# A change to a kernel

A Trainium2 kernel in raw Bass. Each change is traced through the code before it is run; then its result is given, and at the end why.

## The inputs

From the reference program:

~~~python
kernel_name = 'mk_decoder_postln_d1_seqx_r8_24f122'
~~~

The reference program's inputs, by name, type and shape:

~~~text
x: float32 [16, 128, 256]
ctx_512: float32 [16, 128, 64]
L0_attn_Wqkv_w: float32 [288, 256]
L0_attn_Wqkv_b: float32 [288]
L0_attn_out_w: float32 [256, 256]
L0_attn_out_b: float32 [256]
L0_ffn_gate_w: float32 [256, 8]
L0_ffn_base_gate_up: float32 [256, 1024]
L0_ffn_base_down: float32 [512, 256]
L0_ffn_expert_gate_up: float32 [8, 256, 1024]
L0_ffn_expert_down: float32 [8, 512, 256]
~~~

## The kernel

This version passes the check below. Parts that the changes do not touch are left out, as marked.

~~~python
from contextlib import ExitStack
import numpy as np
import concourse.bass as bass
from concourse import mybir
F32 = mybir.dt.float32
F32R = mybir.dt.float32r
BF16 = mybir.dt.bfloat16
ALU = mybir.AluOpType
ACT = mybir.ActivationFunctionType
AX = mybir.AxisListType
B, S, D = 16, 128, 256
HEADS, HD = 16, 16
XKV, XG, XD = 8, 4, 8
INNER, EXPERTS = 512, 8
P = 128
QKV = D + 2 * HD
EPS = 1e-5
MASKED = -1e30
SCALE_S = float(HD) ** -0.5
SCALE_X = float(XD) ** -0.5
GROUP = 512
GROUPS = B * S // GROUP
# ... lines 23 to 42 stand in the diff
MISC_USE = {
    "s_qkv": [("s_qkv_read", 1, 1)],
    "s_turn": [("s_q_read", 2, 1), ("s_q_read", 2, 2), ("s_k_read", 1, 1)],
    "s_shift": [("s_shift_read", 1, 1)],
    "s_out": [("s_out_read", 2, None)],
    "s_proj": [("s_ctx_read", 1, 1)],
    "s_res": [("s_res_read", 1, 1)],
    "c_turn": [("c_q_read", 2, 1), ("c_q_read", 2, 2)],
    "c_shift": [("c_shift_read", 1, 1)],
# ... lines 52 to 64 stand in the diff
    @property
    def exists(self):
        return 0 <= self.off < B if self.i is None else self.off >= 0
def wait(eng, sem, seq, per=1, upto=None):
    assert seq.i is None or seq.exists
    if seq.exists:
        eng.wait_ge(sem, seq.at(per, per if upto is None else upto))
class Ring:
    def __init__(self, slots, uses):
        self.slots, self.uses = slots, uses
        assert 2 * len(uses) % slots == 0
    def _at(self, stage, unit, part):
        return next(n for n, u in enumerate(self.uses) if u[:3] == (stage, unit, part))
    def slot(self, stage, unit, seq, part=0):
        n = self._at(stage, unit, part)
        return ((seq.off - self.uses[n][3]) * len(self.uses) + n) % self.slots
    def wait_free(self, eng, sems, stage, unit, seq, part=0):
        n = self._at(stage, unit, part)
        at = (seq.off - self.uses[n][3]) * len(self.uses) + n
        while True:
            at -= self.slots
            step, m = divmod(at, len(self.uses))
# ... lines 87 to 93 stand in the diff
                return
def rings():
    score, prob, summed, misc = [], [], [], []
    for stage, unit, delta in ORDER:
        if stage in SCORE_USE:
            name, per = SCORE_USE[stage]
            score.append((stage, unit, 0, delta, name, per, unit + 1))
        if stage in PROB_USE:
            name, per = PROB_USE[stage]
            prob.append((stage, unit, 0, delta, name, per, unit + 1))
        if stage == "s_sum" or stage == "c_sum" and unit % 2 == 0:
            name, per = SUM_USE[stage]
            summed.append((stage, unit, 0, delta, name, per, (unit if stage == "s_sum" else unit // 2) + 1))
        for part, (name, per, upto) in enumerate(MISC_USE.get(stage, [])):
            misc.append((stage, unit, part, delta, name, per, unit + 1 if upto is None else upto))
    return Ring(2, score), Ring(4, prob), Ring(2, summed), Ring(2, misc)
def decoder_layer(nc, x, xT, ctx, ctxT, wqkvT, bqkv, woT, bo, gate_w, base_gu, base_down, exp_gu, exp_down, consts, out):
    with ExitStack() as both:
        def sb(name, shape, dt=F32, scope=both):
            return scope.enter_context(nc.sbuf_tensor(name, shape, dt))
        stream = sb("stream", [P, B, D])
        raw_gu0, raw_down0 = sb("raw_gu0", [P, 2, 2 * INNER]), sb("raw_down0", [P, INNER // P, D])
        gu_hi0, gu_lo0 = sb("gu_hi0", [P, 2, 2 * INNER], F32R), sb("gu_lo0", [P, 2, 2 * INNER], F32R)
        down_hi0, down_lo0 = sb("down_hi0", [P, INNER // P, D], F32R), sb("down_lo0", [P, INNER // P, D], F32R)
# ... lines 118 to 123 left out
        attention(nc, x, xT, ctx, ctxT, wqkvT, bqkv, woT, bo, consts, stream, ident, eps, base_gu, base_down,
                  exp_gu, exp_down, weights0)
        experts(nc, gate_w, exp_gu, exp_down, consts, stream, ident, eps, weights0, out)
def load_net(eng, net, raw_gu, raw_down, loaded, gu, down):
    g = gu if net is None else gu[bass.ds(net, 1)].squeeze(0) if not isinstance(net, int) else gu[net]
    d = down if net is None else down[bass.ds(net, 1)].squeeze(0) if not isinstance(net, int) else down[net]
    eng.dma_start(raw_gu[:], g.rearrange("(k p) n -> p k n", p=P)).then_inc(loaded, 16)
    eng.dma_start(raw_down[:], d.rearrange("(k p) n -> p k n", p=P)).then_inc(loaded, 16)
def attention(nc, x, xT, ctx, ctxT, wqkvT, bqkv, woT, bo, consts, stream, ident, eps, base_gu, base_down,
# ... lines 133 to 135 left out
    with ExitStack() as scope:
        def sb(name, shape, dt=F32):
            return scope.enter_context(nc.sbuf_tensor(name, shape, dt))
        def two(name, shape, dt=F32):
            return [sb(f"{name}{p}", shape, dt) for p in range(2)]
# ... lines 141 to 148 left out
        raw_wqkv, raw_wo = sb("raw_wqkv", [P, 2, QKV]), sb("raw_wo", [P, 2, D])
        wqkv_hi, wqkv_lo = sb("wqkv_hi", [P, 2, QKV], F32R), sb("wqkv_lo", [P, 2, QKV], F32R)
        wo_hi, wo_lo = sb("wo_hi", [P, 2, D], F32R), sb("wo_lo", [P, 2, D], F32R)
        b_qkv, b_o = sb("b_qkv", [P, QKV]), sb("b_o", [P, D])
        xT_in, x_in = two("xT_in", [P, 2, S]), two("x_in", [P, D])
        ctxT_in, ctx_in = two("ctxT_in", [96, 2, S]), two("ctx_in", [P, XKV * XD])
        xT_hi, xT_lo = two("xT_hi", [P, 2, S], F32R), two("xT_lo", [P, 2, S], F32R)
        x_bias = two("x_bias", [P, D])
        qkv = sb("qkv", [P, QKV])
        rows_s = sb("rows_s", [P, 9, 96], F32R)
        q_s = two("q_s", [P, 8, S], F32R)
        k_s = two("k_s", [P, 2, S], F32R)
        v_s = two("v_s", [P, 2, 192], F32R)
        max_s = sb("max_s", [P, 32])
        sumT_s = sb("sumT_s", [P, 2, 512])
        rden_s = sb("rden_s", [P, 2, 8])
# ... lines 165 to 171 stand in the diff
        k_c = two("k_c", [P, 2, 4, S], F32R)
        v_c = two("v_c", [P, 2, 640], F32R)
        max_c = sb("max_c", [P, 32])
        sumT_c = sb("sumT_c", [P, 2, 512])
        rden_c = sb("rden_c", [P, 2, 16])
# ... lines 177 to 183 stand in the diff
        names = """consts_loaded consts_set weights_loaded w_hi w_split tables tables_b
            xT_hi_set xT_split x_biased s_qkv_full s_qkv_read s_rows_hi s_rows_lo s_q_full s_q_read s_k_full s_k_read
            s_max_full s_max_read s_shift_full s_shift_read s_main_full s_exp s_prob_hi s_prob_lo s_summed s_sum_read
            s_out_full s_rden s_out_read s_ctx s_ctx_full s_ctx_hi s_ctx_read s_res_full s_res_read s_stats s_mv s_ln s_rsqrt0
# ... lines 188 to 194 stand in the diff
        def f32(ap):
            return ap.bitcast(F32)
# ... lines 197 to 215 stand in the diff
            sp.dma_start(cst[:, 0:3 * P + 22], consts[:, 0:3 * P + 22]).then_inc(sem["consts_loaded"], 16)
            sp.dma_start(raw_wqkv[:], wqkvT.rearrange("(k p) n -> p k n", p=P)).then_inc(sem["weights_loaded"], 16)
            sp.dma_start(b_qkv[:], bqkv.partition_broadcast(P)).then_inc(sem["weights_loaded"], 16)
            sp.dma_start(raw_wo[:], woT.rearrange("(k p) n -> p k n", p=P)).then_inc(sem["weights_loaded"], 16)
            sp.dma_start(b_o[:], bo.partition_broadcast(P)).then_inc(sem["weights_loaded"], 16)
# ... lines 221 to 228 stand in the diff
                sp.dma_start(ctxT_in[p][:], ctxT[:, :, bass.ds(seq.at(S), S)]).then_inc(ctx_loaded[p], 16)
                sp.dma_start(ctx_in[p][:], ctx[bass.ds(seq.at(S), S), :]).then_inc(ctx_loaded[p], 16)
            load(Seq(0))
            load(Seq(1))
            load_net(sp, None, raw_gu0, raw_down0, raw_loaded[0], base_gu, base_down)
            with sp.Fori(0, B // 2 - 1) as i:
                load(Seq(2, i))
                load(Seq(3, i))
        @block.gpsimd
        def _(pool):
            pool.wait_ge(sem["weights_loaded"], 64)
            pool.tensor_scalar(wqkv_hi[:], raw_wqkv[:], 1.0, None, ALU.mult).then_inc(sem["w_hi"], 1)
            pool.tensor_scalar(wo_hi[:], raw_wo[:], 1.0, None, ALU.mult).then_inc(sem["w_hi"], 1)
            pool.wait_ge(sem["w_hi"], 2)
            pool.tensor_tensor(wqkv_lo[:], raw_wqkv[:], f32(wqkv_hi[:]), ALU.subtract).then_inc(sem["w_split"], 1)
# ... lines 244 to 271 stand in the diff
                    ins = pool.tensor_tensor(
# ... lines 273 to 289 stand in the diff
            pool.tensor_tensor(gu_lo0[:], raw_gu0[:], f32(gu_hi0[:]), ALU.subtract).then_inc(gu_split, 1)
            pool.tensor_scalar(down_hi0[:], raw_down0[:], 1.0, None, ALU.mult).then_inc(sem["net0_hi"], 1)
            pool.wait_ge(sem["net0_hi"], 2)
# ... lines 293 to 298 stand in the diff
                wait(act, sem["s_k_full"], seq.back(1))
                wait(act, sem["s_summed"], seq.back(2), 2)
                q = qkv[:, 0:D].rearrange("p (n c) -> p n c", c=32)
                act.copy(rows_s[:, 0:8, 0:32], q)
                act.copy(rows_s[:, 0:8, 64:96], q)
                act.copy(rows_s[:, 8, 0:64].rearrange("p (r d) -> p r d", d=HD), qkv[:, D:D + HD].unsqueeze(1).broadcast_to([P, 4, HD]))
                act.copy(v_s[p][:, :, 0:HD], qkv[:, D + HD:QKV].unsqueeze(1).broadcast_to([P, 2, HD])).then_inc(sem["s_rows_hi"], 1)
            def s_turn(seq, unit):
                wait(act, sem["s_main_full"], seq.back(2), 2)
                for u in range(2):
                    n = misc_ring.slot("s_turn", 0, seq, u)
                    wait(act, sem["s_q_full"], seq, 2, u + 1)
                    act.copy(q_s[seq.odd][0:96, 4 * u:4 * u + 4, :], misc[0:96, n, :].rearrange("p (n t) -> p n t", n=4))\
                        .then_inc(sem["s_q_read"], 1)
            def exp_unit(stage, unit, seq, per, scale, full, exped, hi, lo):
                n, m = score_ring.slot(stage, unit, seq), prob_ring.slot(stage, unit, seq)
                wait(act, sem[full], seq, per, unit + 1)
                prob_ring.wait_free(act, sem, stage, unit, seq)
                act.activation(prob[:, m, :], scores[:, n, :], ACT.Exp, scale=scale).then_inc(sem[exped], 1)
                wait(act, sem[exped], seq, per, unit + 1)
                act.copy(prob_hi[:, m, :], prob[:, m, :]).then_inc(sem[hi], 1)
            def s_main(seq, unit):
                exp_unit("s_main", unit, seq, 2, SCALE_S, "s_main_full", "s_exp", "s_prob_hi", "s_prob_lo")
            def c_main(seq, unit):
                exp_unit("c_main", unit, seq, 4, SCALE_X, "c_main_full", "c_exp", "c_prob_hi", "c_prob_lo")
            def s_sum(seq, unit):
                n = sum_ring.slot("s_sum", unit, seq)
                wait(act, sem["s_summed"], seq, 2, unit + 1)
                wait(act, sem["s_out_full"], seq.back(1), 2, unit + 1)
                act.copy(sumT_s[:, unit, :], sums[:, n, :]).then_inc(sem["s_sum_read"], 1)
            def c_sum(seq, unit):
                if unit % 2 == 0:
                    return
                n = sum_ring.slot("c_sum", unit - 1, seq)
                wait(act, sem["c_summed"], seq, 4, unit + 1)
                wait(act, sem["c_out_full"], seq.back(1), 2, unit // 2 + 1)
                act.copy(sumT_c[:, unit // 2, :], sums[:, n, :]).then_inc(sem["c_sum_read"], 1)
            def s_proj(seq, unit):
                n = misc_ring.slot("s_proj", 0, seq)
                wait(act, sem["s_ctx_full"], seq)
                wait(act, sem["s_res_full"], seq.back(1))
                act.copy(ctxT_hi[:], misc[:, n, 0:2 * S].rearrange("p (k t) -> p k t", k=2)).then_inc(sem["s_ctx_hi"], 1)
            def rsqrt_start(seq, k):
                wait(act, sem[f"{k}_mv"], seq)
                wait(act, sem[f"{k}_newton"], seq.back(1), 4, 4)
                act.activation(norm[k]["ln"][:], norm[k]["mv"][:, 1:2], ACT.Ln, bias=eps[:]).then_inc(sem[f"{k}_ln"], 1)
                wait(act, sem[f"{k}_ln"], seq)
                act.activation(norm[k]["r"][:], norm[k]["ln"][:], ACT.Exp, scale=-0.5).then_inc(sem[f"{k}_rsqrt0"], 1)
            def s_ln(seq, unit):
# ... lines 348 to 362 stand in the diff
                    wait(act, sem["c_q_full"], seq, 2, u + 1)
                    act.copy(q_c[seq.odd][0:96, 4 * u:4 * u + 4, :], misc[0:96, n, :].rearrange("p (n t) -> p n t", n=4))\
                        .then_inc(sem["c_q_read"], 1)
# ... lines 366 to 375 stand in the diff
                dve.memset(f32(v_c[p][:]), 0.0)
            dve.memset(eps[:], EPS).then_inc(sem["tables"], 1)
            dve.wait_ge(sem["tables"], 1)
            for p in range(2):
                dve.memset(f32(v_s[p][:, :, HD:HD + 1]), 1.0)
                ins = dve.memset(f32(v_c[p][:].rearrange("p a (j s) -> p a j s", j=4)[:, :, :, XD:XD + 1]), 1.0)
            ins.then_inc(sem["tables"], 1)
            dve.wait_ge(sem["consts_loaded"], 16)
            dve.tensor_copy(ident[:], cst[:, 0:P])
            dve.tensor_copy(ident_r[:], cst[:, 0:P])
            dve.tensor_copy(ident_b[:], cst[:, 0:P])
            dve.tensor_copy(mask_qk[:], cst[:, P:2 * P].unsqueeze(1).broadcast_to([P, 4, P]))
            dve.tensor_copy(mask_kq[:], cst[:, 2 * P:3 * P].unsqueeze(1).broadcast_to([P, 4, P]))
            for p in range(2):
                dve.tensor_copy(k_s[p][96:128], blk_s[96:128].unsqueeze(2).broadcast_to([32, 2, S]))
                for a in range(2):
                    ins = dve.tensor_copy(k_c[p][96:128, a], blk_c[96:128].unsqueeze(2).broadcast_to([32, 4, S]))
            ins.then_inc(sem["tables"], 1)
            def s_qkv(seq, unit):
                p, n = seq.odd, misc_ring.slot("s_qkv", 0, seq)
                wait(dve, sem["s_qkv_full"], seq)
                wait(dve, sem["s_rows_lo"], seq.back(1))
                dve.tensor_tensor(qkv[:], misc[:, n, 0:QKV], b_qkv[:], ALU.add).then_inc(sem["s_qkv_read"], 1)
                wait(dve, sem["s_rows_hi"], seq)
                dve.tensor_tensor(rows_s[:, 0:8, 32:64], qkv[:, 0:D].rearrange("p (n c) -> p n c", c=32),
                                  f32(rows_s[:, 0:8, 0:32]), ALU.subtract)
                dve.tensor_tensor(rows_s[:, 8, 64:96].rearrange("p (r d) -> p r d", d=HD),
                                  qkv[:, D:D + HD].unsqueeze(1).broadcast_to([P, 2, HD]),
                                  f32(rows_s[:, 8, 0:32]).rearrange("p (r d) -> p r d", d=HD), ALU.subtract)
                dve.tensor_tensor(v_s[p][:, :, HD + 1:2 * HD + 1], qkv[:, D + HD:QKV].unsqueeze(1).broadcast_to([P, 2, HD]),
                                  f32(v_s[p][:, :, 0:HD]), ALU.subtract).then_inc(sem["s_rows_lo"], 1)
            def s_turn(seq, unit):
                n = misc_ring.slot("s_turn", 0, seq, 2)
                wait(dve, sem["s_k_full"], seq)
                wait(dve, sem["s_main_full"], seq.back(2), 2)
                dve.tensor_tensor(k_s[seq.odd][0:96], misc[0:96, n, 0:S].unsqueeze(1).broadcast_to([96, 2, S]),
                                  blk_s[0:96].unsqueeze(2).broadcast_to([96, 2, S]), ALU.mult).then_inc(sem["s_k_read"], 1)
            def row_max(stage, unit, seq, per, full, read, out_, shifted):
                n = score_ring.slot(stage, unit, seq)
                wait(dve, sem[full], seq, per, unit + 1)
                if unit == 0:
                    wait(dve, sem[shifted], seq.back(1))
                dve.tensor_reduce(out_[:, 8 * unit:8 * unit + 8], scores[:, n, :].rearrange("p (h k) -> p h k", k=S),
                                  AX.X, ALU.max).then_inc(sem[read], 1)
            def s_max(seq, unit):
                row_max("s_max", unit, seq, 2, "s_max_full", "s_max_read", max_s, "s_shift_full")
            def c_max(seq, unit):
                row_max("c_max", unit, seq, 4, "c_max_full", "c_max_read", max_c, "c_shift_full")
            def shift_rows(stage, seq, q, neg, full, read):
                n = misc_ring.slot(stage, 0, seq)
                wait(dve, sem[full], seq)
                dve.tensor_tensor(q[seq.odd][96:128], misc[0:32, n, 0:S].unsqueeze(1).broadcast_to([32, 8, S]),
                                  neg.unsqueeze(2).broadcast_to([32, 8, S]), ALU.mult).then_inc(sem[read], 1)
            def s_shift(seq, unit):
                shift_rows("s_shift", seq, q_s, neg_s, "s_shift_full", "s_shift_read")
            def c_shift(seq, unit):
                shift_rows("c_shift", seq, q_c, neg_c, "c_shift_full", "c_shift_read")
            def s_out(seq, b):
                n = misc_ring.slot("s_out", b, seq)
                part = misc[:, n, :].rearrange("p (i h s) -> p i h s", i=4, h=2)
                wait(dve, sem["s_out_full"], seq, 2, b + 1)
                wait(dve, sem["s_ctx"], seq.back(1), 2, b + 1)
                dve.reciprocal(rden_s[:, b, :].rearrange("p (h i) -> p i h", h=2), part[:, :, :, HD:HD + 1].squeeze(3)).then_inc(sem["s_rden"], 1)
                both_parts = part[:, :, :, 0:2 * (HD + 1)].rearrange("p i h (two d) -> p i h d two", two=2)[:, :, :, 0:HD, :]
                dve.tensor_reduce(raw_s[:, b].rearrange("p (h i) d -> p i h d", h=2), both_parts, AX.X, ALU.add)\
# ... lines 441 to 443 left out
                wait(dve, sem["s_ctx_full"], seq.back(2))
                dve.tensor_tensor(ctx_s[seq.odd][:].rearrange("p (n b d) -> p n b d", b=2, d=HD)[:, :, b, :], raw_s[:, b],
                                  rden_s[:, b, :].unsqueeze(2).broadcast_to([P, 8, HD]), ALU.mult).then_inc(sem["s_ctx"], 1)
            def s_proj(seq, unit):
                n = misc_ring.slot("s_proj", 0, seq)
                wait(dve, sem["s_ctx_hi"], seq)
                dve.tensor_tensor(ctxT_lo[:], misc[:, n, 0:2 * S].rearrange("p (k t) -> p k t", k=2), f32(ctxT_hi[:]),
                                  ALU.subtract).then_inc(sem["s_ctx_read"], 1)
            def s_res(seq, unit):
                n = misc_ring.slot("s_res", 0, seq)
                wait(dve, sem["s_res_full"], seq)
                wait(dve, sem["x_biased"], seq)
                wait(dve, sem["x1_set"], seq.back(2))
                dve.tensor_tensor(pre1[seq.odd][:], misc[:, n, 0:D], x_bias[seq.odd][:], ALU.add).then_inc(sem["s_res_read"], 1)
                wait(dve, sem["s_res_read"], seq)
                stats("s", seq, pre1[seq.odd])
            def stats(k, seq, pre):
                wait(dve, sem[f"{k}_mv"], seq.back(1))
                dve.bn_stats(norm[k]["stats"][:], pre[:]).then_inc(sem[f"{k}_stats"], 1)
                wait(dve, sem[f"{k}_newton"], seq.back(1), 4)
                wait(dve, sem[f"{k}_ln"], seq.back(1))
                wait(dve, sem["x1_set" if k == "s" else "x2_set"], seq.back(1))
                wait(dve, sem[f"{k}_stats"], seq)
                dve.memset(norm[k]["t"][:, 0:1], 0.0)
                dve.bn_aggr(norm[k]["mv"][:], norm[k]["stats"][:]).then_inc(sem[f"{k}_mv"], 1)
            def newton(k, seq):
                r, t, mv, s = norm[k]["r"], norm[k]["t"], norm[k]["mv"], sem[f"{k}_newton"]
                wait(dve, sem[f"{k}_rsqrt0"], seq)
                wait(dve, sem["x1_set" if k == "s" else "x2_set"], seq.back(1))
                dve.tensor_tensor(t[:, 0:1], r[:], r[:], ALU.mult).then_inc(s, 1)
                wait(dve, s, seq, 4, 1)
                dve.scalar_tensor_tensor(t[:, 1:2], mv[:, 1:2], EPS, t[:, 0:1], ALU.add, ALU.mult).then_inc(s, 1)
                wait(dve, s, seq, 4, 2)
                dve.tensor_scalar(t[:, 0:1], t[:, 1:2], -0.5, 1.5, ALU.mult, ALU.add).then_inc(s, 1)
                wait(dve, s, seq, 4, 3)
                dve.tensor_tensor(t[:, 2:3], t[:, 0:1], r[:], ALU.mult).then_inc(s, 1)
# ... lines 480 to 495 stand in the diff
                n = misc_ring.slot("c_out", a, seq)
                part = misc[:, n, :].rearrange("p (g j s) -> p g j s", g=4, j=4)
                wait(dve, sem["c_out_full"], seq, 2, a + 1)
                wait(dve, sem["c_ctx"], seq.back(1), 2, a + 1)
                dve.reciprocal(rden_c[:, a, :].rearrange("p (g j) -> p g j", g=4), part[:, :, :, XD:XD + 1].squeeze(3)).then_inc(sem["c_rden"], 1)
                both_parts = part[:, :, :, 0:2 * (XD + 1)].rearrange("p g j (two d) -> p g j d two", two=2)[:, :, :, 0:XD, :]
                dve.tensor_reduce(raw_c[:, a], both_parts, AX.X, ALU.add).then_inc(sem["c_out_read"], 1)
                wait(dve, sem["c_rden"], seq, 2, a + 1)
                wait(dve, sem["c_out_read"], seq, 2, a + 1)
                wait(dve, sem["c_res"], seq.back(1))
                dve.tensor_tensor(ctx_c[:, P * a:P * a + P].rearrange("p (j g d) -> p g j d", j=4, g=4), raw_c[:, a],
                                  rden_c[:, a, :].rearrange("p (g j) -> p g j", g=4).unsqueeze(3).broadcast_to([P, 4, 4, XD]),
                                  ALU.mult).then_inc(sem["c_ctx"], 1)
                if a == 1:
# ... lines 510 to 516 stand in the diff
                newton("c", seq)
                dve.tensor_scalar(stream[:, bass.ds(seq.at(1), 1), :].squeeze(1), pre2[seq.odd][:], norm["c"]["mv"][:, 0:1],
# ... lines 519 to 525 stand in the diff
                pe.matmul(out_, a_hi, w_hi, start=first, stop=False)
                pe.matmul(out_, a_hi, w_lo, start=False, stop=False)
                return pe.matmul(out_, a_lo, w_hi, start=False, stop=last)
            def s_qkv(seq, unit):
                p, n = seq.odd, misc_ring.slot("s_qkv", 0, seq)
                wait(pe, sem["xT_split"], seq)
                misc_ring.wait_free(pe, sem, "s_qkv", 0, seq)
                for k in range(2):
                    mm = three(misc[:, n, 0:QKV], xT_hi[p][:, k, :], xT_lo[p][:, k, :], wqkv_hi[:, k, :], wqkv_lo[:, k, :],
                               k == 0, k == 1)
                mm.then_inc(sem["s_qkv_full"], 1)
            def s_turn(seq, unit):
                wait(pe, sem["s_rows_lo"], seq)
                for u in range(2):
                    n = misc_ring.slot("s_turn", 0, seq, u)
                    misc_ring.wait_free(pe, sem, "s_turn", 0, seq, u)
                    for j in range(4):
                        mm = pe.transpose(misc[0:96, n, S * j:S * j + S].bitcast(F32R), rows_s[:, 4 * u + j, :], ident_r[:])
                    mm.then_inc(sem["s_q_full"], 1)
                n = misc_ring.slot("s_turn", 0, seq, 2)
                misc_ring.wait_free(pe, sem, "s_turn", 0, seq, 2)
                pe.transpose(misc[0:96, n, 0:S].bitcast(F32R), rows_s[:, 8, :], ident_r[:]).then_inc(sem["s_k_full"], 1)
            def s_max(seq, unit):
                p, n = seq.odd, score_ring.slot("s_max", unit, seq)
                wait(pe, sem["s_q_read"], seq, 2, unit + 1)
                wait(pe, sem["s_k_read"], seq)
                score_ring.wait_free(pe, sem, "s_max", unit, seq)
                for bank in range(2):
                    at = 512 * bank
                    pe.matmul(scores[:, n, at:at + 512], ident_b[:], mask_qk[:], start=True, stop=False)
                    for v in range(2):
                        mm = pe.matmul(scores[:, n, at + 256 * v:at + 256 * v + 256], q_s[p][0:96, 4 * unit + 2 * bank + v, :],
                                       k_s[p][0:96], start=False, stop=(v == 1))
                mm.then_inc(sem["s_max_full"], 1)
            def shift(stage, seq, maxima, read, per, full):
                n = misc_ring.slot(stage, 0, seq)
                wait(pe, sem[read], seq, per)
                misc_ring.wait_free(pe, sem, stage, 0, seq)
                pe.transpose(misc[0:32, n, 0:S], maxima[:], ident[:]).then_inc(sem[full], 1)
            def s_shift(seq, unit):
                shift("s_shift", seq, max_s, "s_max_read", 2, "s_shift_full")
            def c_shift(seq, unit):
                shift("c_shift", seq, max_c, "c_max_read", 4, "c_shift_full")
            def s_main(seq, b):
                p, n = seq.odd, score_ring.slot("s_main", b, seq)
                wait(pe, sem["s_shift_read"], seq)
                score_ring.wait_free(pe, sem, "s_main", b, seq)
                for bank in range(2):
                    at = 512 * bank
                    pe.matmul(scores[:, n, at:at + 512], ident_b[:], mask_kq[:], start=True, stop=False)
                    mm = pe.matmul(scores[:, n, at:at + 512], k_s[p][:, b, :], q_s[p][:, 4 * bank:4 * bank + 4, :],
                                   start=False, stop=True)
                mm.then_inc(sem["s_main_full"], 1)
            def s_sum(seq, b):
                p, n, m = seq.odd, sum_ring.slot("s_sum", b, seq), prob_ring.slot("s_main", b, seq)
                wait(pe, sem["s_prob_lo"], seq, 2, b + 1)
                sum_ring.wait_free(pe, sem, "s_sum", b, seq)
# ... lines 583 to 588 left out
            def turn_sums(stage, seq, unit, source, read, full):
# ... lines 590 to 592 left out
                for j in range(4):
                    mm = pe.transpose(misc[:, n, S * j:S * j + S], source[:, unit, S * j:S * j + S], ident[:])
                mm.then_inc(sem[full], 1)
            def s_out(seq, b):
                turn_sums("s_out", seq, b, sumT_s, "s_sum_read", "s_out_full")
            def c_out(seq, a):
                turn_sums("c_out", seq, a, sumT_c, "c_sum_read", "c_out_full")
            def s_proj(seq, unit):
                n = misc_ring.slot("s_proj", 0, seq)
                wait(pe, sem["s_ctx"], seq, 2)
                misc_ring.wait_free(pe, sem, "s_proj", 0, seq)
# ... lines 604 to 606 left out
            def s_res(seq, unit):
                n = misc_ring.slot("s_res", 0, seq)
                wait(pe, sem["s_ctx_read"], seq)
                misc_ring.wait_free(pe, sem, "s_res", 0, seq)
# ... lines 611 to 614 left out
            def c_turn(seq, unit):
                wait(pe, sem["c_rows_lo"], seq)
                for u in range(2):
                    n = misc_ring.slot("c_turn", 0, seq, u)
                    misc_ring.wait_free(pe, sem, "c_turn", 0, seq, u)
                    for j in range(4):
                        mm = pe.transpose(misc[0:96, n, S * j:S * j + S].bitcast(F32R), rows_c[:, 4 * u + j, :], ident_r[:])
                    mm.then_inc(sem["c_q_full"], 1)
            def c_max(seq, unit):
                p, n = seq.odd, score_ring.slot("c_max", unit, seq)
                wait(pe, sem["c_q_read"], seq, 2, unit // 2 + 1)
                wait(pe, sem["ctx_k_set"], seq)
                score_ring.wait_free(pe, sem, "c_max", unit, seq)
# ... lines 628 to 631 left out
            def c_main(seq, unit):
                p, n, a = seq.odd, score_ring.slot("c_main", unit, seq), unit // 2
                wait(pe, sem["c_shift_read"], seq)
                score_ring.wait_free(pe, sem, "c_main", unit, seq)
# ... lines 636 to 639 left out
            def c_sum(seq, unit):
# ... lines 641 to 643 left out
                wait(pe, sem["ctx_v_set"], seq)
                if unit % 2 == 0:
                    sum_ring.wait_free(pe, sem, "c_sum", unit, seq)
# ... lines 647 to 651 left out
                mm.then_inc(sem["c_summed"], 1)
            pe.wait_ge(sem["tables"], 3)
            pe.wait_ge(sem["w_split"], 2)
            run(pe, dict(s_qkv=s_qkv, s_turn=s_turn, s_max=s_max, s_shift=s_shift, s_main=s_main, s_sum=s_sum, s_out=s_out,
                         s_proj=s_proj, s_res=s_res, c_turn=c_turn, c_max=c_max, c_shift=c_shift, c_main=c_main,
                         c_sum=c_sum, c_out=c_out))
def experts(nc, gate_w, exp_gu, exp_down, consts, stream, ident, eps, weights0, out):
    raw_gu0, raw_down0, gu_hi0, gu_lo0, down_hi0, down_lo0, raw_loaded, gu_split, down_split = weights0
    with ExitStack() as scope:
        def sb(name, shape, dt=F32):
            return scope.enter_context(nc.sbuf_tensor(name, shape, dt))
# ... lines 663 to 683 left out
        stats, mv = sb("stats", [P, B, 6]), sb("mv", [P, B, 2])
# ... lines 685 to 688 left out
        sem = {n: scope.enter_context(nc.semaphore("b_" + n)) for n in names}
        def f32(ap):
            return ap.bitcast(F32)
        def run(eng, net):
            net(Seq(0))
            with eng.Fori(0, EXPERTS // 2) as i:
                net(Seq(1, i))
                net(Seq(2, i))
        def upto(eng, s, seq, per, plus):
            if seq.i is not None or per * seq.off + plus > 0:
                eng.wait_ge(s, seq.at(per, plus))
        block = scope.enter_context(nc.Block())
        @block.sync
        def _(sp):
            sp.dma_start(raw_gate[:], gate_w.rearrange("(k p) n -> p k n", p=P)).then_inc(sem["gate_loaded"], 16)
            sp.dma_start(descending[:], consts[:, 3 * P + 22:3 * P + 22 + EXPERTS]).then_inc(sem["gate_loaded"], 16)
            def load(seq):
                sp.wait_ge(gu_split, seq.at(1, -1))
                sp.wait_ge(down_split, seq.at(1, -1))
# ... lines 708 to 714 left out
            for g in range(GROUPS):
                sp.wait_ge(sem["normed"], g + 1)
                sp.dma_start(tiles[:, TILES * g:TILES * g + TILES, :], stream[:, TILES * g:TILES * g + TILES, :]).then_inc(sem["stored"], 16)
            sp.wait_ge(sem["stored"], 16 * GROUPS)
        @block.gpsimd
        def _(pool):
# ... lines 721 to 723 left out
            pool.tensor_tensor(gate_lo[:], raw_gate[:], f32(gate_hi[:]), ALU.subtract).then_inc(sem["gate_split"], 1)
            def split_next(seq, k):
                q = 1 - seq.odd
                if k == 0:
                    upto(pool, sem["y_full"], seq, 8, 0)
                    nxt = 32 * ((seq.off + 1) // 2 + 1)
                    pool.wait_ge(raw_loaded[q], nxt if seq.i is None else seq.i * 32 + nxt)
                hi, lo, raw = ((gu_hi[q][:, k, :], gu_lo[q][:, k, :], raw_gu[q][:, k, :]) if k < 2 else
                               (down_hi[q][:], down_lo[q][:], raw_down[q][:]))
                pool.tensor_tensor(hi, raw, zeros[:, 0:1024] if k < 2 else zeros[:, 0:1024].rearrange("p (a b) -> p a b", b=D),
                                   ALU.add).then_inc(sem["w_hi"], 1)
# ... lines 735 to 738 left out
            def net(seq, last=False):
                for g in range(GROUPS):
                    for c in range(4):
                        upto(pool, sem["hidden_hi_set"], seq, 16, 4 * g + c + 1)
                        upto(pool, sem["y_full"], seq, 8, 2 * g - 2)
                        pool.tensor_tensor(hidden_lo[g % 2][:, c], hidden[g % 2][:, c], f32(hidden_hi[g % 2][:, c]),
                                           ALU.subtract).then_inc(sem["hidden_lo_set"], 1)
# ... lines 746 to 754 left out
        def _(act):
            for g in range(GROUPS):
                act.wait_ge(sem["sT_full"], g + 1)
                act.copy(sT_hi[:, :, GROUP * g:GROUP * g + GROUP], y[:, g % 2]).then_inc(sem["sT_hi_set"], 1)
            act.wait_ge(sem["step"], 2)
            act.activation(gates["e"][:], gates["shifted"][:], ACT.Exp).then_inc(sem["exps"], 1)
            def net(seq):
                for g in range(GROUPS):
                    for c in range(4):
                        at = 4 * g + c
                        upto(act, sem["inner_full"], seq, 16, at + 1)
                        upto(act, sem["hidden_set"], seq, 16, at - 1)
# ... lines 767 to 770 left out
            def high(seq, g, c):
                upto(act, sem["hidden_set"], seq, 16, 4 * g + c + 1)
                upto(act, sem["y_full"], seq, 8, 2 * g - 2)
                act.copy(hidden_hi[g % 2][:, c], hidden[g % 2][:, c]).then_inc(sem["hidden_hi_set"], 1)
            run(act, net)
            act.preload_act_table_set("natural_log_exp_and_others")
            for g in range(GROUPS):
                a, b = TILES * g, TILES * g + TILES
                act.wait_ge(sem["aggr"], g + 1)
                act.activation(lnv[:, a:b], mv[:, a:b, 1:2].squeeze(2), ACT.Ln, bias=eps[:]).then_inc(sem["ln_set"], 1)
# ... lines 781 to 783 left out
        def _(dve):
            dve.memset(share[:, :, 0:1], 1.0)
            dve.memset(zeros[:], 0.0)
            for g in range(GROUPS):
                dve.wait_ge(sem["sT_hi_set"], g + 1)
                cols = slice(GROUP * g, GROUP * g + GROUP)
                dve.tensor_tensor(sT_lo[:, :, cols], y[:, g % 2], f32(sT_hi[:, :, cols]), ALU.subtract).then_inc(sem["sT_set"], 1)
# ... lines 791 to 793 left out
            def then(ins):
                done[0] += 1
                ins.then_inc(sem["step"], 1)
                dve.wait_ge(sem["step"], done[0])
# ... lines 798 to 820 left out
            then(dve.tensor_tensor(gates["both"][:], gates["first"][:], gates["second"][:], ALU.add))
# ... lines 822 to 834 left out
            def net(seq):
                for g in range(GROUPS):
                    for c in range(4):
                        at = 4 * g + c
                        upto(dve, sem["silu_set"], seq, 16, at + 1)
                        upto(dve, sem["hidden_lo_set"], seq, 16, at - 7)
# ... lines 841 to 873 left out
        def _(pe):
# ... lines 875 to 898 left out
            def inner_products(seq, g):
# ... lines 900 to 903 left out
                for c in range(4):
                    upto(pe, sem["hidden_set"], seq, 16, 4 * g + c - 1)
                    for half in range(2):
                        bank = 2 * (c % 2) + half
                        at = slice(INNER * half + P * c, INNER * half + P * c + P)
# ... lines 909 to 937 left out
            pe.wait_ge(sem["step"], 2)
            run(pe, net)
            outer_products(Seq(NETS - 1), GROUPS - 1)
def constants():
# ... lines 942 to 946 left out
    at = 3 * P
# ... lines 948 to 974 left out
~~~

## The check

Each version is built for the chip and then run in the instruction-level simulator with its race detector on. The run must end, and the outputs must be finite and agree with the reference within bounds. A version can fail by a data race, a semaphore race, a deadlock, NaN or inf, wrong values, a read of memory that it has not written, or a refusal by the build. The simulator fills memory that was never written with NaN and refuses most reads of bytes that still belong to an earlier tile.

## Change 1, to the kernel above

~~~diff
--- before.py
+++ after.py
@@ -23,20 +23,18 @@
 TILES = GROUP // P
 NETS = EXPERTS + 1
 ORDER = [
-    ("s_qkv", 0, 2), ("c_max", 0, 0), ("c_max", 1, 0),
-    ("s_turn", 0, 2), ("c_max", 2, 0), ("c_max", 3, 0),
-    ("s_max", 0, 1), ("s_max", 1, 1), ("c_shift", 0, 0),
-    ("s_shift", 0, 1), ("c_main", 0, 0), ("c_main", 1, 0),
-    ("s_main", 0, 1), ("c_sum", 0, 0), ("c_main", 2, 0),
-    ("s_sum", 0, 1), ("s_main", 1, 1), ("c_sum", 1, 0), ("c_main", 3, 0),
-    ("s_sum", 1, 1), ("s_out", 0, 1), ("c_sum", 2, 0),
-    ("s_out", 1, 1), ("s_proj", 0, 1), ("c_sum", 3, 0), ("c_out", 0, 0),
-    ("s_res", 0, 1), ("c_out", 1, 0), ("s_ln", 0, 1), ("c_ln", 0, 0), ("c_turn", 0, 1),
+    ("c_main", 1, -1), ("c_max", 0, 0), ("s_split", 0, 3), ("s_sum", 1, 1), ("c_ln", 0, -2), ("s_out", 0, 1),
+    ("c_main", 2, -1), ("c_max", 1, 0), ("c_sum", 0, -1), ("s_shift", 0, 2), ("s_out", 1, 1), ("s_qkv", 0, 3),
+    ("c_main", 3, -1), ("c_max", 2, 0), ("c_sum", 1, -1), ("s_proj", 0, 1),
+    ("s_main", 0, 2), ("c_max", 3, 0), ("c_sum", 2, -1), ("s_turn", 0, 3), ("s_res", 0, 1), ("c_keys", 0, 1),
+    ("s_main", 1, 2), ("s_max", 0, 3), ("c_sum", 3, -1), ("c_shift", 0, 0), ("c_out", 0, -1), ("s_ln", 0, 1), ("c_rows", 0, 1),
+    ("c_main", 0, 0), ("s_max", 1, 3), ("s_sum", 0, 2), ("c_out", 1, -1), ("c_turn", 0, 1), ("c_values", 0, 1),
 ]
 DELTAS = [d for _, _, d in ORDER]
 FIRST_STEP, LAST_STEP = -max(DELTAS), B - 1 - min(DELTAS)
-LOOP_FROM = 2
-LOOP_STEPS = (B - max(DELTAS) - LOOP_FROM) // 2 * 2
+UNROLL = 4
+LOOP_FROM = 2 - min(DELTAS)
+LOOP_STEPS = (B - max(DELTAS) - LOOP_FROM) // UNROLL * UNROLL
 SCORE_USE = {"s_max": ("s_max_read", 2), "s_main": ("s_exp", 2), "c_max": ("c_max_read", 4), "c_main": ("c_exp", 4)}
 PROB_USE = {"s_main": ("s_summed", 2), "c_main": ("c_summed", 4)}
 SUM_USE = {"s_sum": ("s_sum_read", 2), "c_sum": ("c_sum_read", 2)}
@@ -52,13 +50,13 @@
     "c_out": [("c_out_read", 2, None)],
 }
 class Seq:
-    def __init__(self, off, i=None):
-        self.off, self.i = off, i
+    def __init__(self, off, i=None, stride=2):
+        self.off, self.i, self.stride = off, i, stride
     def at(self, per, plus=0):
         v = per * self.off + plus
-        return v if self.i is None else self.i * (2 * per) + v
+        return v if self.i is None else self.i * (self.stride * per) + v
     def back(self, n):
-        return Seq(self.off - n, self.i)
+        return Seq(self.off - n, self.i, self.stride)
     @property
     def odd(self):
         return self.off % 2
@@ -87,7 +85,7 @@
             _, _, _, delta, name, per, upto = self.uses[m]
             if step + delta < -2 * len(self.uses):
                 return
-            before = Seq(step + delta, seq.i)
+            before = Seq(step + delta, seq.i, seq.stride)
             assert seq.i is None or before.exists
             if before.exists:
                 eng.wait_ge(sems[name], before.at(per, upto))
@@ -165,7 +163,7 @@
         raw_s = sb("raw_s", [P, 2, 8, HD])
         ctx_s = two("ctx_s", [P, D])
         ctxT_hi, ctxT_lo = sb("ctxT_hi", [P, 2, S], F32R), sb("ctxT_lo", [P, 2, S], F32R)
-        pre1, x1 = two("pre1_", [P, D]), two("x1_", [P, D])
+        pre1, x1 = two("pre1_", [P, D]), [sb(f"x1_{p}", [P, D]) for p in range(UNROLL)]
         rows_c = sb("rows_c", [P, 8, 96], F32R)
         q_c = two("q_c", [P, 8, S], F32R)
         k_split = sb("k_split", [96, 2, S], F32R)
@@ -177,7 +175,6 @@
         raw_c = sb("raw_c", [P, 2, 4, 4, XD])
         ctx_c = sb("ctx_c", [P, D])
         pre2 = two("pre2_", [P, D])
-        in_zero = sb("in_zero_t", [P, 2, S])
         prob, prob_hi, prob_lo = sb("prob", [P, 4, 1024]), sb("prob_hi", [P, 4, 1024], F32R), sb("prob_lo", [P, 4, 1024], F32R)
         norm = {k: dict(stats=sb(f"stats_{k}", [P, 6]), mv=sb(f"mv_{k}", [P, 2]), ln=sb(f"ln_{k}", [P, 1]),
                         r=sb(f"r_{k}", [P, 1]), t=sb(f"t_{k}", [P, 3])) for k in "sc"}
@@ -188,7 +185,7 @@
             s_newton x1_set
             ctx_k_hi ctx_k_lo ctx_k_set ctx_v_hi ctx_v_set c_rows_hi c_rows_lo c_q_full c_q_read c_max_full c_max_read c_shift_full
             c_shift_read c_main_full c_exp c_prob_hi c_prob_lo c_summed c_sum_read c_out_full c_rden c_out_read c_ctx c_res
-            c_stats c_mv c_ln c_rsqrt0 c_newton x2_set net0_hi in_zero""".split()
+            c_stats c_mv c_ln c_rsqrt0 c_newton x2_set net0_hi""".split()
         sem = {n: scope.enter_context(nc.semaphore(n)) for n in names}
         x_loaded = [scope.enter_context(nc.semaphore(f"x_loaded{p}")) for p in range(2)]
         ctx_loaded = [scope.enter_context(nc.semaphore(f"ctx_loaded{p}")) for p in range(2)]
@@ -197,19 +194,19 @@
         def run(eng, stages):
             def step(s, i=None):
                 for stage, unit, delta in ORDER:
-                    seq = Seq(s + delta, i)
+                    seq = Seq(s + delta, i, UNROLL)
                     if stage in stages and seq.exists:
                         stages[stage](seq, unit)
             for s in range(FIRST_STEP, LOOP_FROM):
                 step(s)
-            with eng.Fori(0, LOOP_STEPS // 2) as i:
-                step(LOOP_FROM, i)
-                step(LOOP_FROM + 1, i)
+            with eng.Fori(0, LOOP_STEPS // UNROLL) as i:
+                for u in range(UNROLL):
+                    step(LOOP_FROM + u, i)
             for s in range(LOOP_FROM + LOOP_STEPS, LAST_STEP + 1):
                 step(s)
         def loaded_value(seq):
             v = 32 * (seq.off // 2 + 1)
-            return v if seq.i is None else seq.i * 32 + v
+            return v if seq.i is None else seq.i * (16 * seq.stride) + v
         block = scope.enter_context(nc.Block())
         @block.sync
         def _(sp):
@@ -221,8 +218,8 @@
             def load(seq):
                 p = seq.odd
                 wait(sp, sem["xT_split"], seq.back(2))
+                sp.dma_start(xT_in[p][:], xT.rearrange("(k p) t -> p k t", p=P)[:, :, bass.ds(seq.at(S), S)]).then_inc(x_loaded[p], 16)
                 wait(sp, sem["x_biased"], seq.back(2))
-                sp.dma_start(xT_in[p][:], xT.rearrange("(k p) t -> p k t", p=P)[:, :, bass.ds(seq.at(S), S)]).then_inc(x_loaded[p], 16)
                 sp.dma_start(x_in[p][:], x[bass.ds(seq.at(S), S), :]).then_inc(x_loaded[p], 16)
                 wait(sp, sem["ctx_k_lo"], seq.back(2))
                 wait(sp, sem["ctx_v_set"], seq.back(2))
@@ -244,28 +241,22 @@
             pool.tensor_tensor(wo_lo[:], raw_wo[:], f32(wo_hi[:]), ALU.subtract).then_inc(sem["w_split"], 1)
             def s_qkv(seq, unit):
                 p = seq.odd
-                pool.wait_ge(x_loaded[p], loaded_value(seq))
-                wait(pool, sem["s_qkv_full"], seq.back(2))
-                pool.tensor_tensor(xT_hi[p][:], xT_in[p][:], in_zero[:], ALU.add).then_inc(sem["xT_hi_set"], 1)
                 wait(pool, sem["xT_hi_set"], seq)
                 pool.tensor_tensor(xT_lo[p][:], xT_in[p][:], f32(xT_hi[p][:]), ALU.subtract).then_inc(sem["xT_split"], 1)
-                wait(pool, sem["s_res_read"], seq.back(2))
-                pool.tensor_tensor(x_bias[p][:], x_in[p][:], b_o[:], ALU.add).then_inc(sem["x_biased"], 1)
             def s_main(seq, unit):
                 n = prob_ring.slot("s_main", unit, seq)
                 wait(pool, sem["s_prob_hi"], seq, 2, unit + 1)
                 pool.tensor_tensor(prob_lo[:, n, :], prob[:, n, :], f32(prob_hi[:, n, :]), ALU.subtract).then_inc(sem["s_prob_lo"], 1)
+                if unit == 1:
+                    p = seq.odd
+                    wait(pool, sem["s_res_read"], seq.back(2))
+                    pool.tensor_tensor(x_bias[p][:], x_in[p][:], b_o[:], ALU.add).then_inc(sem["x_biased"], 1)
             def c_main(seq, unit):
                 n = prob_ring.slot("c_main", unit, seq)
                 wait(pool, sem["c_prob_hi"], seq, 4, unit + 1)
                 pool.tensor_tensor(prob_lo[:, n, :], prob[:, n, :], f32(prob_hi[:, n, :]), ALU.subtract).then_inc(sem["c_prob_lo"], 1)
-            def c_turn(seq, unit):
-                p = seq.odd
-                pool.wait_ge(ctx_loaded[p], loaded_value(seq))
-                wait(pool, sem["ctx_k_set"], seq.back(1))
-                pool.tensor_tensor(k_split[:], ctxT_in[p][:], in_zero[0:96], ALU.add).then_inc(sem["ctx_k_hi"], 1)
-                wait(pool, sem["ctx_k_hi"], seq)
-                pool.tensor_tensor(k_split[64:96], ctxT_in[p][64:96], f32(k_split[64:96]), ALU.subtract).then_inc(sem["ctx_k_lo"], 1)
+            def c_keys(seq, unit):
+                p = seq.odd
                 wait(pool, sem["ctx_k_lo"], seq)
                 wait(pool, sem["c_main_full"], seq.back(2), 4)
                 for a in range(2):
@@ -273,17 +264,14 @@
                         k_c[p][0:96, a], f32(k_split[:, a, :]).unsqueeze(1).broadcast_to([96, 4, S]),
                         blk_c[0:96].unsqueeze(2).broadcast_to([96, 4, S]), ALU.mult)
                 ins.then_inc(sem["ctx_k_set"], 1)
-                wait(pool, sem["c_summed"], seq.back(2), 4)
+            def c_values(seq, unit):
+                p = seq.odd
                 place = v_c[p][:].rearrange("p a (j s) -> p a j s", j=4)
-                src = ctx_in[p][:].rearrange("p (a j d) -> p a j d", a=2, j=4)
-                pool.tensor_tensor(place[:, :, :, 0:XD], src, in_zero[:, 0, 0:64].rearrange("p (a j d) -> p a j d", a=2, j=4),
-                                   ALU.add).then_inc(sem["ctx_v_hi"], 1)
                 wait(pool, sem["ctx_v_hi"], seq)
-                pool.tensor_tensor(place[:, :, :, XD + 1:2 * XD + 1], src, f32(place[:, :, :, 0:XD]), ALU.subtract)\
-                    .then_inc(sem["ctx_v_set"], 1)
-            pool.wait_ge(sem["in_zero"], 1)
+                pool.tensor_tensor(place[:, :, :, XD + 1:2 * XD + 1], ctx_in[p][:].rearrange("p (a j d) -> p a j d", a=2, j=4),
+                                   f32(place[:, :, :, 0:XD]), ALU.subtract).then_inc(sem["ctx_v_set"], 1)
             pool.wait_ge(sem["tables"], 3)
-            run(pool, dict(s_qkv=s_qkv, s_main=s_main, c_main=c_main, c_turn=c_turn))
+            run(pool, dict(s_split=s_qkv, s_main=s_main, c_main=c_main, c_keys=c_keys, c_values=c_values))
             pool.wait_ge(raw_loaded[0], 32)
             pool.tensor_scalar(gu_hi0[:], raw_gu0[:], 1.0, None, ALU.mult).then_inc(sem["net0_hi"], 1)
             pool.wait_ge(sem["net0_hi"], 1)
@@ -293,6 +281,21 @@
             pool.tensor_tensor(down_lo0[:], raw_down0[:], f32(down_hi0[:]), ALU.subtract).then_inc(down_split, 1)
         @block.scalar
         def _(act):
+            def c_keys(seq, unit):
+                p = seq.odd
+                act.wait_ge(ctx_loaded[p], loaded_value(seq))
+                wait(act, sem["ctx_k_set"], seq.back(1))
+                act.copy(k_split[:], ctxT_in[p][:]).then_inc(sem["ctx_k_hi"], 1)
+            def c_values(seq, unit):
+                p = seq.odd
+                wait(act, sem["c_summed"], seq.back(2), 4)
+                act.copy(v_c[p][:].rearrange("p a (j s) -> p a j s", j=4)[:, :, :, 0:XD],
+                         ctx_in[p][:].rearrange("p (a j d) -> p a j d", a=2, j=4)).then_inc(sem["ctx_v_hi"], 1)
+            def s_split(seq, unit):
+                p = seq.odd
+                act.wait_ge(x_loaded[p], loaded_value(seq))
+                wait(act, sem["s_qkv_full"], seq.back(2))
+                act.copy(xT_hi[p][:], xT_in[p][:]).then_inc(sem["xT_hi_set"], 1)
             def s_qkv(seq, unit):
                 p = seq.odd
                 wait(act, sem["s_qkv_read"], seq)
@@ -348,15 +351,16 @@
                 rsqrt_start(seq, "s")
             def c_ln(seq, unit):
                 rsqrt_start(seq, "c")
-            def c_turn(seq, unit):
+            def c_rows(seq, unit):
                 wait(act, sem["x1_set"], seq)
                 wait(act, sem["c_q_full"], seq.back(1), 2)
                 for part in (0, 2):
                     for a in range(2):
                         ins = act.copy(
                             rows_c[:, 4 * a:4 * a + 4, 32 * part:32 * part + 32].rearrange("p g (j d) -> p g j d", j=4),
-                            x1[seq.odd][:, P * a:P * a + P].rearrange("p (j g d) -> p g j d", j=4, g=4))
+                            x1[seq.off % UNROLL][:, P * a:P * a + P].rearrange("p (j g d) -> p g j d", j=4, g=4))
                 ins.then_inc(sem["c_rows_hi"], 1)
+            def c_turn(seq, unit):
                 wait(act, sem["c_main_full"], seq.back(2), 4)
                 for u in range(2):
                     n = misc_ring.slot("c_turn", 0, seq, u)
@@ -366,10 +370,10 @@
             act.preload_act_table_set("natural_log_exp_and_others")
             act.wait_ge(sem["tables"], 3)
             run(act, dict(s_qkv=s_qkv, s_turn=s_turn, s_main=s_main, c_main=c_main, s_sum=s_sum, c_sum=c_sum,
-                          s_proj=s_proj, s_ln=s_ln, c_ln=c_ln, c_turn=c_turn))
+                          s_proj=s_proj, s_ln=s_ln, c_ln=c_ln, c_turn=c_turn, c_rows=c_rows, c_keys=c_keys,
+                          c_values=c_values, s_split=s_split))
         @block.vector
         def _(dve):
-            dve.memset(in_zero[:], 0.0).then_inc(sem["in_zero"], 1)
             dve.memset(max_s[:], 0.0)
             for p in range(2):
                 dve.memset(f32(v_s[p][:]), 0.0)
@@ -480,16 +484,20 @@
                 wait(dve, s, seq, 4, 4)
             def s_ln(seq, unit):
                 newton("s", seq)
-                wait(dve, sem["c_rows_lo"], seq.back(2))
-                wait(dve, sem["c_res"], seq.back(2))
-                dve.tensor_scalar(x1[seq.odd][:], pre1[seq.odd][:], norm["s"]["mv"][:, 0:1], norm["s"]["t"][:, 2:3],
+                if seq.i is not None or seq.off >= UNROLL:
+                    wait(dve, sem["c_res"], seq.back(UNROLL))
+                dve.tensor_scalar(x1[seq.off % UNROLL][:], pre1[seq.odd][:], norm["s"]["mv"][:, 0:1], norm["s"]["t"][:, 2:3],
                                   ALU.subtract, ALU.mult).then_inc(sem["x1_set"], 1)
-            def c_turn(seq, unit):
+            def c_keys(seq, unit):
+                p = seq.odd
+                wait(dve, sem["ctx_k_hi"], seq)
+                dve.tensor_tensor(k_split[64:96], ctxT_in[p][64:96], f32(k_split[64:96]), ALU.subtract).then_inc(sem["ctx_k_lo"], 1)
+            def c_rows(seq, unit):
                 wait(dve, sem["c_rows_hi"], seq)
                 for a in range(2):
                     ins = dve.tensor_tensor(
                         rows_c[:, 4 * a:4 * a + 4, 32:64].rearrange("p g (j d) -> p g j d", j=4),
-                        x1[seq.odd][:, P * a:P * a + P].rearrange("p (j g d) -> p g j d", j=4, g=4),
+                        x1[seq.off % UNROLL][:, P * a:P * a + P].rearrange("p (j g d) -> p g j d", j=4, g=4),
                         f32(rows_c[:, 4 * a:4 * a + 4, 0:32]).rearrange("p g (j d) -> p g j d", j=4), ALU.subtract)
                 ins.then_inc(sem["c_rows_lo"], 1)
             def c_out(seq, a):
@@ -510,7 +518,7 @@
                     wait(dve, sem["c_ctx"], seq, 2)
                     wait(dve, sem["x1_set"], seq)
                     wait(dve, sem["x2_set"], seq.back(2))
-                    dve.tensor_tensor(pre2[seq.odd][:], ctx_c[:], x1[seq.odd][:], ALU.add).then_inc(sem["c_res"], 1)
+                    dve.tensor_tensor(pre2[seq.odd][:], ctx_c[:], x1[seq.off % UNROLL][:], ALU.add).then_inc(sem["c_res"], 1)
                     wait(dve, sem["c_res"], seq)
                     stats("c", seq, pre2[seq.odd])
             def c_ln(seq, unit):
@@ -519,7 +527,7 @@
                                   norm["c"]["t"][:, 2:3], ALU.subtract, ALU.mult).then_inc(sem["x2_set"], 1)
             dve.wait_ge(sem["tables"], 3)
             run(dve, dict(s_qkv=s_qkv, s_turn=s_turn, s_max=s_max, c_max=c_max, s_shift=s_shift, c_shift=c_shift,
-                          s_out=s_out, s_proj=s_proj, s_res=s_res, s_ln=s_ln, c_turn=c_turn, c_out=c_out, c_ln=c_ln))
+                          s_out=s_out, s_proj=s_proj, s_res=s_res, s_ln=s_ln, c_rows=c_rows, c_out=c_out, c_ln=c_ln, c_keys=c_keys))
         @block.tensor
         def _(pe):
             def three(out_, a_hi, a_lo, w_hi, w_lo, first, last):
~~~

### Trace

1. Hunks in order.
 - `ORDER` is replaced, with deltas from -2 to 3. `UNROLL = 4`, `LOOP_FROM = 2 - min(DELTAS)`, and `LOOP_STEPS` is a multiple of 4.
 - `Seq` gains `stride`; `back` and `wait_free` carry it.
 - `x1` grows from 2 to 4 buffers. `in_zero` (tile, semaphore, memset) goes away.
 - `run` unrolls by 4; `loaded_value` uses `16 * seq.stride`.
 - SP `load` issues the xT DMA before the `x_biased` wait.
 - Pool: the xT split keeps only the low half, `x_bias` moves to `s_main` unit 1, and `c_turn` becomes `c_keys`/`c_values`.
 - ACT: gains `c_keys`, `c_values` and `s_split`; `c_turn` is cut into `c_rows` and `c_turn`.
 - DVE: `c_keys` added, `c_turn` becomes `c_rows`, and the `s_ln` waits change.

2. Loop numbers. The steps run from -3 to 17. `LOOP_FROM` = 4 and `LOOP_STEPS` = (16-3-4)//4*4 = 8, so there are two trips covering steps 4..11, then 12..17 follow. The smallest offset in the loop is `c_ln` at 2, and its deepest back is 1. `c_out` has offset 3 and back(2) gives 1. `s_ln` has offset 5 and back(4) gives 1. The `assert` in `wait` holds. The largest is `s_split` at off 10, i=1: 14, which exists.
 `at` gives i*4*per. `loaded_value` for offset 7, i=1 is 32*4+64 = 192; sequence 11 needs 32*(11//2+1) = 192. It agrees. SP keeps its own loop with stride 2, 7 trips, sequences 2..15.

3. Ring sizes. Uses per step: score 12, prob 6, sums 4, misc 14. Four steps shift each ring by 48, 24, 16 and 56, all multiples of its slot count, so static slots stay right across trips. The constructor's `2 * len(uses) % slots` is 0 for each.

4. Prob ring: can a slot wait on a sum issued later? Order in step s: c_main1(s-1), c_main2, c_main3, s_main0(s+2), s_main1, c_main0(s). Four uses back:
 - c_main1 waits c_main3(s-2), freed by c_sum3 in step s-1.
 - c_main2 waits s_main0(s+1), freed by s_sum0 in step s-1.
 - c_main3 waits s_main1(s+1), freed by `("s_sum", 1, 1)`, row one of step s.
 - s_main0 waits c_main0(s-1), freed by c_sum0 in row two.
 - s_main1 waits c_main1, freed by c_sum1 in row three.
 - c_main0 waits c_main2, freed by c_sum2 in row four.
 Every release is earlier in the order that all engines follow, so there is no cycle.

5. Misc, score and sums rings. Misc order: s_out0, s_shift, s_out1, s_qkv, s_proj, s_turn ×3, s_res, c_shift, c_out0, c_out1, c_turn ×2. Each use waits on the reader of the use two before. Inside `s_turn`, part 2 waits `s_q_read` count 1, which ACT raises from part 0. Score releases (`s_exp`, `c_exp`, the max reads) lie in their own stage. Sums order is s_sum1, c_sum0, c_sum2, s_sum0; c_sum0 and c_sum1 share a slot with no other use between them. The counts stay monotone: s_sum0(s+2) in step s precedes s_sum1(s+2) in step s+1.

6. xT and x inputs. Does Pool read `x_in` without a load wait? Its `x_loaded` wait is gone. ACT does `act.wait_ge(x_loaded[p], loaded_value(seq))` for 32 per sequence, which covers both DMAs at their full 16, then raises `xT_hi_set`; Pool waits `xT_hi_set` in `s_split`, a step before `s_main` unit 1 of that sequence. The order is transitive.
 Could an early xT DMA of seq+2 fill the count? It waits `xT_split(seq)`, which follows that ACT wait. Partial counts cannot be taken for the whole: 32·k needs all of the earlier DMAs. The Trainium skill (DMA page) warns of two in-flight DMAs sharing a semaphore; here the wait takes their whole sum.
 `x_in` reload waits `x_biased(seq-2)`; `xT_in` reload waits `xT_split(seq-2)`, which follows both readers.

7. Does the SP queue deadlock? Step s needs xT(s+3), behind load(s+2), whose ctx part waits `ctx_k_lo(s)` and `ctx_v_set(s)`, both in step s-1. load(s+3) waits `x_biased(s+1)`, in step s-1. At the start, step -1 needs load(2): x_biased(0) comes from s_main1(0) in step -2. Its ctx wait on c_keys(0), step -1, only holds load(3), needed in step 0. No cycle.

8. `x_bias`: the write for s+2 waits `s_res_read(s)`, raised in step s-1; `s_res(s+1)` in step s reads what step s-1 set.

9. ctx path. ACT writes `k_split` after `ctx_k_set(seq-1)`; DVE rewrites rows 64:96 after `ctx_k_hi`; Pool reads after `ctx_k_lo`. Both DVE inputs start at partition 64, so the quadrant hazard does not apply. k_c(s+1) waits `c_main_full(s-1)` 4, from row three; c_keys is row four. ACT's `v_c` write waits `c_summed(s-1)` 4, c_sum3 in row five; c_values ends row six. Pool's low half follows `ctx_v_hi`, and ctx_in was covered by ACT's wait for both ctx DMAs. ACT waits `tables` 3 before its run, so the memsets precede. SBUF operands are legal for each engine.

10. `x1` with the `c_rows_lo` wait removed: may x1(seq) overwrite x1(seq-4) while read? Its readers are ACT and DVE in `c_rows`, and DVE in `c_out`. `c_res(seq-4)` is raised by that last DVE read; the attention for that sequence depends on `c_rows_lo`, itself after `c_rows_hi`. Sequences 0..3 have no predecessor. DVE reading its own x1 in `c_rows` is ordered through `x1_set` to ACT and back by `c_rows_hi`, so the stale same-engine read of the Trainium skill's VectorE page is avoided.
 `rows_c` is rewritten only after `c_q_full(seq-1)` 2.

11. Norm state. stats("c") for s-1 in row six waits `x2_set(s-2)`, produced by `("c_ln", 0, -2)` in row one. `s_res(s+1)` waits `x1_set(s)`, a step back. `max_s`: s_max(s+3) waits s_shift_full(s+2), row two. `max_c`: c_max(s) waits c_shift_full(s-1), a step back. v_s: s_qkv(s+3) waits s_summed(s+1) 2, row one. q_s: s_turn(s+3) waits s_main_full(s+1), a step back. q_c: c_turn(s+1) waits c_main_full(s-1) 4, row three. All are earlier.

12. Space. Printed tiles per partition after the change: shared 53248; projection weights 15232; inputs 12800; qkv and rows_s 4608; q_s through rden_s 17600; raw_s through x1 11264; rows_c through rden_c 35072; raw_c, ctx_c, pre2 4096; prob 49152; norm 104. Sum 203176. Constants whose declarations are left out, from their use (cst about 1656, identities 1280, two bf16 masks 2048), bring about 208200 plus small tiles. The Trainium skill (SBUF page) gives 224 - 16, about 208 KiB. Net growth is 2048 - 1024 = 1024. It fits with about 4.5 KiB left, though hidden declarations keep this inexact.

13. Removed names. No printed line still uses `in_zero`; `experts` uses its own `zeros`. Each stage in `MISC_USE` still occurs in `ORDER`, and `c_rows`, `c_keys`, `c_values`, `s_split` use no ring.

14. Weighing: no race, cycle or unwritten read is found. The riskiest new access is Pool's `x_in` read in `s_main`, closed by ACT's `x_loaded` wait through `xT_hi_set`. The remaining doubt is the narrow space total and the lines left out. The forecast is a pass.

Verdict before the run: it passes the check (chance of passing: 86 in 100).

### Result

The version passed the check.

## Why change 1 passed

A near version failed with a data race:

~~~text
RaceCondition: Serialization hazard (Pool instruction with Q7 core 4 reading SBUF partitions 64-79 then Pool instruction with Q7 core 0 reading SBUF partitions 64-79): the earlier instruction is Pool instruction #16 and engine Pool is only synchronized with Pool instructions through #15 when the current instruction issues; two Q7 cores both reading, or both writing, the same 16 SBUF partitions at the same time can corrupt data and hang the Pool engine (seen on trn2 hardware). Make the Pool engine wait for the earlier instruction's completion before it issues the current one.
Earlier instruction:
[cut]
~~~

From that version to this one:

~~~diff
--- before.py
+++ after.py
@@ -258,6 +258,4 @@
             def c_keys(seq, unit):
                 p = seq.odd
-                wait(pool, sem["ctx_k_hi"], seq)
-                pool.tensor_tensor(k_split[64:96], ctxT_in[p][64:96], f32(k_split[64:96]), ALU.subtract).then_inc(sem["ctx_k_lo"], 1)
                 wait(pool, sem["ctx_k_lo"], seq)
                 wait(pool, sem["c_main_full"], seq.back(2), 4)
@@ -491,4 +489,8 @@
                 dve.tensor_scalar(x1[seq.off % UNROLL][:], pre1[seq.odd][:], norm["s"]["mv"][:, 0:1], norm["s"]["t"][:, 2:3],
                                   ALU.subtract, ALU.mult).then_inc(sem["x1_set"], 1)
+            def c_keys(seq, unit):
+                p = seq.odd
+                wait(dve, sem["ctx_k_hi"], seq)
+                dve.tensor_tensor(k_split[64:96], ctxT_in[p][64:96], f32(k_split[64:96]), ALU.subtract).then_inc(sem["ctx_k_lo"], 1)
             def c_rows(seq, unit):
                 wait(dve, sem["c_rows_hi"], seq)
@@ -526,5 +528,5 @@
             dve.wait_ge(sem["tables"], 3)
             run(dve, dict(s_qkv=s_qkv, s_turn=s_turn, s_max=s_max, c_max=c_max, s_shift=s_shift, c_shift=c_shift,
-                          s_out=s_out, s_proj=s_proj, s_res=s_res, s_ln=s_ln, c_rows=c_rows, c_out=c_out, c_ln=c_ln))
+                          s_out=s_out, s_proj=s_proj, s_res=s_res, s_ln=s_ln, c_rows=c_rows, c_out=c_out, c_ln=c_ln, c_keys=c_keys))
         @block.tensor
         def _(pe):
~~~

The easiest place to break is the low-half subtract of `k_split[64:96]`. The near version kept it on Pool, with operands that start at partition 64. Its core 0 then reads partitions 64-79, where core 4 reads for an operand that starts at partition 0. The message names exactly that: core 4 in Pool instruction #16, then core 0, with Pool synchronized only through #15. The earlier instruction's text is cut; in the first `c_keys` it is likely the `prob_lo` subtract of `s_main`.

The kernel before the change had the same subtract on Pool. There `wait(pool, sem["ctx_k_hi"], seq)` waited for Pool's own add just before it. In the near version ACT raises `ctx_k_hi`, so the same wait no longer covers Pool's previous instruction.

This version moves the subtract to DVE: `dve.tensor_tensor(k_split[64:96], ctxT_in[p][64:96], ...)`. Every printed Pool operand now starts at partition 0, so successive instructions give each 16 partitions to the same core. Pool's `c_keys` waits `ctx_k_lo`, which DVE raises after `ctx_k_hi`.

The rule that two cores must not read the same partitions at once comes from the message. The GPSIMD page of the Trainium skill adds that a core starts its next instruction without waiting for the others.

On a chip. No chip run of this version is shown, and a pass in the simulator leaves that open.

The trace in hindsight. The forecast was right. Step 9 came nearest: it followed `k_split` from ACT to DVE to Pool through `ctx_k_hi` and `ctx_k_lo`. It tested the rows at 64 only for DVE's quadrant hazard, and did not ask why the subtract left Pool or what start partitions Pool's operands have. Step 14 named the `x_in` read as the riskiest access, so the risk shown by the near run stayed unexamined. The byte sum of 203176 in step 12 recounts correctly; its constants rested on left-out declarations, and the build's success settles that doubt. The ring and ordering steps 3 to 11 agree with the code.

To carry over. When a producer moves off Pool, check whether a Pool wait on its semaphore also ordered Pool against its own previous instruction, and whether a Pool operand starting at another partition follows without such a wait.
